# A change to a kernel

A Trainium2 kernel in raw Bass. Each change is traced through the code before it is run; then its result is given, and at the end why.

## The inputs

From the reference program:

~~~python
kernel_name = 'mk_dlrm_tower_d1_rec_r8_c3a659'
~~~

The reference program's inputs, by name, type and shape:

~~~text
dense_ctx: float32 [2048, 16]
ids: int32 [2048, 39]
tbl_0: float32 [1000, 16]
tbl_1: float32 [1250, 16]
tbl_2: float32 [12500, 16]
tbl_3: float32 [12500, 16]
tbl_4: float32 [125000, 16]
tbl_5: float32 [125000, 16]
tbl_6: float32 [1000, 16]
tbl_7: float32 [1000, 16]
tbl_8: float32 [1000, 16]
tbl_9: float32 [125000, 16]
tbl_10: float32 [125000, 16]
tbl_11: float32 [1250, 16]
tbl_12: float32 [1000, 16]
tbl_13: float32 [12500, 16]
tbl_14: float32 [1250, 16]
tbl_15: float32 [1250, 16]
tbl_16: float32 [12500, 16]
tbl_17: float32 [1000, 16]
tbl_18: float32 [1250, 16]
tbl_19: float32 [125000, 16]
tbl_20: float32 [1250, 16]
tbl_21: float32 [1000, 16]
tbl_22: float32 [125000, 16]
tbl_23: float32 [1000, 16]
tbl_24: float32 [125000, 16]
tbl_25: float32 [1000, 16]
tbl_26: float32 [1250, 16]
tbl_27: float32 [1000, 16]
tbl_28: float32 [1250, 16]
tbl_29: float32 [1250, 16]
tbl_30: float32 [1000, 16]
tbl_31: float32 [12500, 16]
tbl_32: float32 [125000, 16]
tbl_33: float32 [1250, 16]
tbl_34: float32 [125000, 16]
tbl_35: float32 [1250, 16]
tbl_36: float32 [1250, 16]
tbl_37: float32 [1000, 16]
tbl_38: float32 [1250, 16]
W_top1: float32 [272, 512]
b_top1: float32 [512]
W_top2: float32 [512, 256]
b_top2: float32 [256]
W_top3: float32 [256, 1]
L0_rec_W0: float32 [1521, 128]
L0_rec_W1: float32 [4992, 128]
~~~

## The kernel

This version passes the check below. Lines that stand in the diff are not repeated here, as marked.

~~~python
import numpy as np
import concourse.bass as bass
from concourse import mybir
from contextlib import ExitStack
F32, F32R, BF16, I32 = mybir.dt.float32, mybir.dt.float32r, mybir.dt.bfloat16, mybir.dt.int32
ACT, ALU = mybir.ActivationFunctionType, mybir.AluOpType
BATCH, FIELDS, DIM = 2048, 39, 16
OUT = 128
DENSE, HID1, HID2 = 16, 512, 256
P = 128
TILE = 128
SUPER = 256
CHUNK = 32
COLS = CHUNK * DIM
N_SUPER = BATCH // SUPER
CHUNKS = SUPER // CHUNK
TILE_CHUNKS = TILE // CHUNK
PARTS = 3
ROWS = PARTS * FIELDS
ROTATIONS = ((0, 1, 6, 31, 0), (0, 2, 12, 23, 13), (0, 3, 7, 22, 0))
SLOTS = 5
SLOT_DMAS = [16 * sum(r[u] > 0 for r in ROTATIONS) for u in range(SLOTS)]
SLOT_PAIRS = ((0, 1), (0, 2), (1, 2), (0, 3), (1, 3), (2, 3), (0, 4))
GROUPS = len(SLOT_PAIRS)
LAST, LAST_ROWS = GROUPS - 1, 2 * FIELDS
WEIGHTS = GROUPS + 1
SUBS = COLS // P
# ... lines 28 to 34 stand in the diff
MOMENTS_AT = 3
TURN_X1_AT = 1
# ... lines 37 to 68 stand in the diff
            return ctx.enter_context(nc.sbuf_tensor(name, shape, dt))
        def sem(name):
            return ctx.enter_context(nc.semaphore(name))
        w0_high = sb("w0_high", [ROWS, WEIGHTS, OUT], F32R)
        w0_low = sb("w0_low", [ROWS, WEIGHTS, OUT], F32R)
        w1_sb = sb("w1_sb", [OUT, FIELDS, OUT])
        top1a_sb = sb("top1a_sb", [P, 2, HID1])
        top2_sb = sb("top2_sb", [P, HID1 // P, HID2])
# ... lines 77 to 97 stand in the diff
        x1_turned = sb("x1_turned", [OUT, COLS])
        x1_sb = sb("x1_sb", [P, 2, SUBS * OUT])
        diag = sb("diag", [P, 2, SUBS, SUB_SAMPLES, MOMENTS])
        moments = sb("moments", [OUT, 2, MOMENTS, TILE])
        res_sb = sb("res_sb", [P, 2, SUPER])
        hid1_sb = sb("hid1_sb", [P, HID1 // P, SUPER])
        hid2_sb = sb("hid2_sb", [P, HID2 // P, SUPER])
        y_sb = sb("y_sb", [1, SUPER])
        waited = sb("waited", [1, 2])
        scratch = moments[:ROWS, 0].rearrange("p m b -> p (m b)")
# ... lines 108 to 113 stand in the diff
        cin2_ps = ctx.enter_context(nc.psum_tensor("cin2_ps", [OUT, TILE], F32))
# ... lines 115 to 136 stand in the diff
        cin1_done, x1_turn, x1_done = sem("cin1_done"), sem("x1_turn"), sem("x1_done")
        diag_sel, diag_done = sem("diag_sel"), sem("diag_done")
        mom_sum, mom_done = sem("mom_sum"), sem("mom_done")
        cin2_sum, res_done = sem("cin2_sum"), sem("res_done")
        hid1_sum, hid1_done = sem("hid1_sum"), sem("hid1_done")
        hid2_sum, hid2_done = sem("hid2_sum"), sem("hid2_done")
        y_sum, y_done, y_stored = sem("y_sum"), sem("y_done"), sem("y_stored")
        def at_least(eng, semaphore, value):
            if not isinstance(value, int) or value > 0:
                eng.wait_ge(semaphore, value)
        def over_superblocks(eng, one):
            one(0)
            with eng.Fori(1, N_SUPER - 1) as sb_i:
                one(sb_i)
# ... lines 151 to 156 stand in the diff
            if isinstance(s, int) and s == 0:
                return None
            return TOP_AT_LAST.get((k, g)) if is_last(s) else TOP_AT.get((k, g))
# ... lines 160 to 168 stand in the diff
                    for j in range(PARTS):
# ... lines 170 to 185 stand in the diff
            sp.dma_start(w1_sb[:, :, :], w1).then_inc(w1_loaded, 16)
            for dst, src in ((top1a_sb, w_top1a), (top2_sb, w_top2), (top3_sb, w_top3),
                             (bias1_sb, b_top1), (bias2_sb, b_top2)):
# ... lines 189 to 197 stand in the diff
                             y_sb[:, :]).then_inc(y_stored, 16)
            rotate(0, 0)
            rotate(1, 1)
            def superblock(s):
# ... lines 202 to 210 stand in the diff
            store_y(N_SUPER - 1)
            sp.wait_ge(y_stored, 16 * N_SUPER)
        @block.gpsimd
        def _(pool):
            nc.gpsimd.memset(diag[:, 0], 0.0).then_inc(ones_ready, 1)
            nc.gpsimd.memset(diag[:, 1], 0.0).then_inc(ones_ready, 1)
            def superblock(s, b):
                for t in range(2):
                    for f in range(FIELDS):
                        pool.indirect_dma_start(
                            out=emb[:, b, t, f * DIM:(f + 1) * DIM], out_offset=None, in_=tables[f],
                            in_offset=bass.IndirectOffsetOnAxis(ap=idx_sb[:, b, t, f:f + 1], axis=0),
                        ).then_inc(gathered[t], 16)
            def before_next(s):
# ... lines 225 to 231 stand in the diff
            pool.wait_ge(waited_ready, 1)
            pool.wait_ge(idx_ready, 1)
            superblock(0, 0)
            before_next(0)
            with pool.Fori(0, N_SUPER // 2 - 1) as pair:
                superblock(2 * pair + 1, 1)
                before_next(2 * pair + 1)
                superblock(2 * pair + 2, 0)
                before_next(2 * pair + 2)
# ... lines 241 to 267 stand in the diff
                at_least(act, pairs_used, n + 1 - GROUPS)
                nc.scalar.copy(pairs_high[:, g, :], pairs[:, bp, :]).then_inc(pairs_rounded, 1)
            def store_cin1(c, k):
                act.wait_ge(pairs_used, GROUPS * (c + 1))
                at_least(act, x1_turn, c)
                nc.scalar.copy(x1_turned[:, :], cin1_ps[k % 2][:, :]).then_inc(cin1_done, 1)
            def store_x1(c, k):
                act.wait_ge(x1_turn, c + 1)
                at_least(act, mom_sum, SUBS * (c - 1))
                nc.scalar.copy(x1_sb[:, k % 2, :], x1_ps[:, :]).then_inc(x1_done, 1)
            def store_moments(c, k, j):
                act.wait_ge(mom_sum, SUBS * c + j + 1)
                first = (k % TILE_CHUNKS * SUBS + j) * SUB_SAMPLES
                nc.scalar.copy(moments[:, k // TILE_CHUNKS, :, first:first + SUB_SAMPLES],
                               mom_ps[j % 2][:, :MOM].rearrange("p (b m) -> p m b", m=MOMENTS)).then_inc(mom_done, 1)
            def store_sums(s, t):
                act.wait_ge(mom_done, SUBS * TILE_CHUNKS * (2 * s + t + 1))
                nc.scalar.copy(res_sb[:, 0, t * TILE:(t + 1) * TILE], moments[:, t, FIELDS, :]).then_inc(res_done, 1)
            def store_cin2(s, t):
                act.wait_ge(cin2_sum, 2 * s + t + 1)
                nc.scalar.copy(res_sb[:, 1, t * TILE:(t + 1) * TILE], cin2_ps[:, :]).then_inc(res_done, 1)
            def hidden1(s, half, sums):
                act.wait_ge(hid1_sum, 2 * s + half + 1)
                for j in range(2):
                    o = 2 * half + j
                    nc.scalar.activation(hid1_sb[:, o, :], sums[j], ACT.Relu,
                                         bias=bias1_sb[:, o:o + 1]).then_inc(hid1_done, 1)
            def hidden2(s, sums):
                act.wait_ge(hid2_sum, s + 1)
                for j in range(HID2 // P):
                    nc.scalar.activation(hid2_sb[:, j, :], sums[j], ACT.Relu,
                                         bias=bias2_sb[:, j:j + 1]).then_inc(hid2_done, 1)
            def store_result(s):
                act.wait_ge(y_sum, s + 1)
                at_least(act, y_stored, 16 * s)
                nc.scalar.copy(y_sb[:, :], top_ps[0:1, 0, :]).then_inc(y_done, 1)
            TOP_STEPS = [lambda s: hidden1(s, 0, top_halves), lambda s: hidden1(s, 1, top_halves),
                         lambda s: hidden2(s, top_halves), store_result]
            def superblock(s):
                first = isinstance(s, int) and s == 0
# ... lines 308 to 314 stand in the diff
                    if before:
# ... lines 316 to 338 stand in the diff
                        store_sums(s - 1, 1)
                        store_cin2(s - 1, 1)
                    if k == 2 * TILE_CHUNKS - 1:
                        store_sums(s, 0)
                        store_cin2(s, 0)
            act.wait_ge(dense_loaded, 32)
            nc.scalar.copy(dense_parts[:, 0, :], dense_raw).then_inc(dense_split, 1)
            act.wait_ge(dense_split, 2)
            nc.scalar.copy(dense_parts[:, 1, :], dense_rest).then_inc(dense_split, 1)
            act.wait_ge(w0_ready, 1)
# ... lines 349 to 362 stand in the diff
            over_superblocks(act, superblock)
            c = N_SUPER * CHUNKS - 1
            store_cin1(c, CHUNKS - 1)
            store_x1(c, CHUNKS - 1)
            for j in range(SUBS):
                store_moments(c, CHUNKS - 1, j)
            store_sums(N_SUPER - 1, 1)
            store_cin2(N_SUPER - 1, 1)
            hidden1(N_SUPER - 1, 0, end_hidden1[:2])
            hidden1(N_SUPER - 1, 1, end_hidden1[2:])
            hidden2(N_SUPER - 1, end_hidden2)
# ... lines 374 to 395 stand in the diff
                dve.wait_ge(pairs_rounded, n + 1)
                at_least(dve, pairs_used, n + 1 - GROUPS)
                nc.vector.tensor_tensor(pairs_low[:r, g, :], pairs[:r, bp, :], pairs_high[:r, g, :].bitcast(F32),
                                        ALU.subtract).then_inc(pairs_split, 1)
            def fill_diagonal(c, k):
                dve.wait_ge(diag_sel, c + 1)
                at_least(dve, mom_sum, SUBS * (c - 1))
                fields = misc_ps[:, :SUBS * FIELDS].rearrange("p (j m) -> p j m", m=FIELDS)
                shape = [P, SUBS, SUB_SAMPLES, FIELDS]
                nc.vector.tensor_tensor(
                    diag[:, k % 2, :, :, 0:FIELDS], fields.unsqueeze(2).to_broadcast(shape),
                    mask_sb[:, :].unsqueeze(1).unsqueeze(3).to_broadcast(shape), ALU.mult,
                ).then_inc(diag_done, 1)
            def take_indices(s, b):
                nc.vector.tensor_copy(idx_sb[:, b], ids_sb[:, bass.ds(2 * s, 2), :]).then_inc(idx_ready, 1)
            dve.wait_ge(ids_loaded, 16)
# ... lines 412 to 418 stand in the diff
            dve.wait_ge(dense_split, 1)
            nc.vector.tensor_tensor(dense_rest, dense_raw, dense_parts[:, 0, :], ALU.subtract).then_inc(dense_split, 1)
            dve.wait_ge(dense_split, 3)
            nc.vector.tensor_tensor(dense_parts[:, 2, :], dense_rest, dense_parts[:, 1, :], ALU.subtract).then_inc(dense_split, 1)
            dve.wait_ge(pair_loaded, 16)
            nc.vector.tensor_tensor(w0_sb[:, :, :], pair_raw[:, :, 0, :], pair_raw[:, :, 1, :], ALU.add).then_inc(w0_ready, 1)
# ... lines 425 to 437 stand in the diff
                        if g >= LOW_LAG:
# ... lines 439 to 450 stand in the diff
                        take_indices(s + 2, s % 2)
            over_superblocks(dve, superblock)
            for g in range(GROUPS - LOW_LAG, GROUPS):
                low_pairs(N_SUPER * CHUNKS - 1, CHUNKS - 1, g)
# ... lines 455 to 476 stand in the diff
                if g == 0:
                    at_least(pe, cin1_done, c - 1)
                if g == LAST:
                    mm(cin1_ps[k % 2][:, :], w0_low[:, LAST, :], pairs_high[:, g, :], start=False, stop=False)
                    pe.wait_ge(high_copied, 16 * (c + 1))
                    last = mm(cin1_ps[k % 2][:, :], w0_low[:, LAST + 1, :], pairs_low[:, g, :], start=False, stop=True)
                else:
                    mm(cin1_ps[k % 2][:, :], w0_high[:, g, :], pairs_high[:, g, :], start=(g == 0), stop=False)
                    mm(cin1_ps[k % 2][:, :], w0_low[:, g, :], pairs_high[:, g, :], start=False, stop=False)
                    last = mm(cin1_ps[k % 2][:, :], w0_high[:, g, :], pairs_low[:, g, :], start=False, stop=False)
                last.then_inc(pairs_used, 1)
            def turn_x1(c):
                pe.wait_ge(cin1_done, c + 1)
# ... lines 490 to 496 stand in the diff
                    pe.wait_ge(x1_done, c + 1)
                    pe.wait_ge(diag_done, c + 1)
                at_least(pe, mom_done, SUBS * c + j - 1)
                mm(mom_ps[j % 2][:, :MOM], x1_sb[:, k % 2, j * OUT:(j + 1) * OUT], diag[:, k % 2, j, :, :],
                   start=True, stop=True).then_inc(mom_sum, 1)
            def cin2(s, t, fields):
                for m in fields:
                    if m == 0:
                        pe.wait_ge(mom_done, SUBS * TILE_CHUNKS * (2 * s + t + 1))
                        at_least(pe, res_done, 2 * (2 * s + t))
                    last = mm(cin2_ps[:, :], w1_sb[:, m, :], moments[:, t, m, :], start=(m == 0), stop=(m == FIELDS - 1))
                    if m == FIELDS - 1:
                        last.then_inc(cin2_sum, 1)
            def hidden1(s, half):
                if half:
                    pe.wait_ge(hid1_done, 4 * s + 2)
                else:
                    pe.wait_ge(res_done, 4 * (s + 1))
                    at_least(pe, y_done, s)
                for j in range(2):
                    o = (2 * half + j) * P
                    for i in range(2):
                        mm(top_ps[:, j, :], top1a_sb[:, i, o:o + P], res_sb[:, i, :], start=(i == 0), stop=False)
                    last = mm(top_ps[:, j, :], dense_sb[:, BATCH + o:BATCH + o + P],
                              dense_sb[:, bass.ds(s * SUPER, SUPER)], start=False, stop=True)
                last.then_inc(hid1_sum, 1)
            def hidden2(s):
                pe.wait_ge(hid1_done, 4 * (s + 1))
                for j in range(HID2 // P):
                    for i in range(HID1 // P):
                        last = mm(top_ps[:, j, :], top2_sb[:, i, j * P:(j + 1) * P], hid1_sb[:, i, :],
                                  start=(i == 0), stop=(i == HID1 // P - 1))
                last.then_inc(hid2_sum, 1)
            def result(s):
                pe.wait_ge(hid2_done, 2 * (s + 1))
                for i in range(HID2 // P):
                    last = mm(top_ps[0:1, 0, :], top3_sb[:, i:i + 1], hid2_sb[:, i, :],
# ... lines 534 to 547 stand in the diff
            pe.wait_ge(top_loaded, 5 * 16)
            pe.wait_ge(dense_ready, 2 * 16 * len(DENSE_PAIRS))
            def shared_use(s, k, use):
                first, last = isinstance(s, int) and s == 0, is_last(s)
                uses = [u for _, u in shared_uses(k, first, last)]
                c = CHUNKS * s + k
# ... lines 554 to 578 stand in the diff
                    c = CHUNKS * s + k
                    before = not (first and k == 0)
                    uses = dict(shared_uses(k, first, is_last(s)))
                    for g in range(GROUPS):
                        if g in uses:
                            shared_use(s, k, uses[g])
                        cin1(c, k, g)
                        if g == TURN_X1_AT and before:
                            turn_x1(c - 1)
                        if g >= MOMENTS_AT and before:
                            sum_moments(c - 1, (k - 1) % CHUNKS, g - MOMENTS_AT)
                        slot = (k % TILE_CHUNKS - 1) * GROUPS + g - CIN2_AT
                        if slot >= 0 and not (first and k < TILE_CHUNKS):
                            fields = range(slot * CIN2_STEP, min(FIELDS, (slot + 1) * CIN2_STEP))
                            if k < TILE_CHUNKS:
                                cin2(s - 1, 1, fields)
                            else:
                                cin2(s, 0, fields)
                        if top_step(s, k, g) is not None:
                            TOP_STEPS[top_step(s, k, g)](s - 1)
            over_superblocks(pe, superblock)
            c = N_SUPER * CHUNKS - 1
            turn_x1(c)
            for j in range(SUBS):
                sum_moments(c, CHUNKS - 1, j)
            end = N_SUPER - 1
            pe.wait_ge(y_done, end)
            for o in range(HID1 // P):
                mm(end_hidden1[o], dense_sb[:, BATCH + o * P:BATCH + (o + 1) * P],
                   dense_sb[:, end * SUPER:BATCH], start=True, stop=False)
            cin2(end, 1, range(FIELDS))
            for i in range(2):
                pe.wait_ge(res_done, 4 * end + 3 + i)
                for o in range(HID1 // P):
                    last = mm(end_hidden1[o], top1a_sb[:, i, o * P:(o + 1) * P], res_sb[:, i, :],
                              start=False, stop=(i == 1))
                    if i == 1 and o % 2:
                        last.then_inc(hid1_sum, 1)
            for i in range(HID1 // P):
                pe.wait_ge(hid1_done, 4 * end + i + 1)
                for j in range(HID2 // P):
                    last = mm(end_hidden2[j], top2_sb[:, i, j * P:(j + 1) * P], hid1_sb[:, i, :],
# ... lines 621 to 629 stand in the diff
    a, b = np.array(SLOT_PAIRS).T
    first, second = turn[:, a], turn[:, b]
    repeated = np.where(j == PARTS - 1, ROTATIONS[1][SLOTS - 1], second[:, LAST])
    x = (m[:, None] + np.c_[first, first[:, LAST]]) % FIELDS
    y = (m[:, None] + np.c_[second, repeated]) % FIELDS
    return x * FIELDS + y, y * FIELDS + x, x == y
def kernel(**inputs):
    import concourse.bacc as bacc
    from concourse.bass_utils import run_bass_kernel_spmd
    a = {k: np.ascontiguousarray(v) for k, v in inputs.items()}
    w0, rows = a["L0_rec_W0"], pair_rows()
    pair_w = np.stack([w0[rows[0]], w0[rows[1]]], axis=2)
    pair_w[rows[2], 1] = 0
    arrays = {
        "dense_t": a["dense_ctx"].T,
        "ids": np.pad(a["ids"], ((0, SUPER), (0, 0))).reshape(-1, TILE, FIELDS).transpose(1, 0, 2),
        **{f"tbl_{f}": a[f"tbl_{f}"] for f in range(FIELDS)},
        "pair_w": pair_w,
        "w1": a["L0_rec_W1"].reshape(FIELDS, OUT, OUT).transpose(1, 0, 2),
        "w_top1a": a["W_top1"][:2 * P].reshape(2, P, HID1).transpose(1, 0, 2),
        "w_top1b": a["W_top1"][2 * P:],
        "b_top1": a["b_top1"].reshape(HID1 // P, P).T,
# ... lines 652 to 658 stand in the diff
    arrays = {f"in_{k}": np.ascontiguousarray(v) for k, v in arrays.items()}
    nc = bacc.Bacc("TRN2", target_bir_lowering=False, num_devices=1)
    ap = {k[3:]: nc.dram_tensor(k, v.shape, mybir.dt.from_np(v.dtype), kind="ExternalInput").ap()
          for k, v in arrays.items()}
# ... lines 663 to 668 stand in the diff
~~~

## The check

Each version is built for the chip and then run in the instruction-level simulator with its race detector on. The run must end, and the outputs must be finite and agree with the reference within bounds. A version can fail by a data race, a semaphore race, a deadlock, NaN or inf, wrong values, a read of memory that it has not written, or a refusal by the build. The simulator fills memory that was never written with NaN and refuses most reads of bytes that still belong to an earlier tile.

## Change 1, to the kernel above

~~~diff
--- before.py
+++ after.py
@@ -28,7 +28,8 @@
 SUB_SAMPLES = P // DIM
 DENSE_PAIRS = ((0, 0), (0, 1), (1, 0), (0, 2), (2, 0), (1, 1), (1, 2), (2, 1))
 MOMENTS = FIELDS + 1
-TURN = DIM // 2
+TURN = 4
+QUARTERS = DIM // TURN
 PAIR_BUFS = 4
 HIGH_AHEAD = 4
 LOW_LAG = 2
@@ -37,32 +38,33 @@
 DIAG_AT, DIAG_EARLY = 6, 4
 TOP_AT = {(4, 1): 0, (4, 4): 1, (CHUNKS, 1): 2, (CHUNKS, 5): 3}
 TOP_AT_LAST = {(4, 1): 0, (4, 4): 1, (6, 1): 2, (6, 5): 3}
+TURNS_AT = 3
+REPEAT_AT = 6
 CIN2_AT = 1
 CIN2_STEP = -(-FIELDS // (GROUPS * (TILE_CHUNKS - 1) - CIN2_AT))
 GATHERED = FIELDS * 16
 def in_first_tile(k, start):
     return start and k < TILE_CHUNKS
-def split_at(k, start, what):
-    if in_first_tile(k, start):
-        steps = {"high": (2, 0), "rest": (2, 5), "middle": (2, 3), "low": (3, 1)}
-    else:
-        steps = {"high": (1, 3), "rest": (2, 1), "middle": (1, 5), "low": (2, 3)}
-    chunk, group = steps[what]
-    return group if k % TILE_CHUNKS == chunk else None
 def shared_uses(k, start, last):
     at = k % TILE_CHUNKS
     if in_first_tile(k, start):
-        uses = {2: [(1, "diag")], 3: [(0, "turn0"), (1, "turn1"), (2, "base1"), (3, "diag"), (5, "base2")]}.get(at)
-    else:
-        uses = {2: [(0, "diag"), (3, "turn0"), (5, "turn1"), (6, "base2")]}.get(at)
-    uses = uses or [(1, "diag"), (4, "base2")]
+        if at == 3:
+            return [(0, "turn0"), (1, "turn1"), (2, "turn2"), (3, "turn3"), (4, "diag")]
+    elif at == 2:
+        turns = [] if last and k >= TILE_CHUNKS else [(g, f"turn{g - TURNS_AT}") for g in range(TURNS_AT, GROUPS)]
+        return [(0, "diag")] + turns
+    return [(1, "diag")]
+def taken(k, g, start, last):
+    quarter = g - (3 if in_first_tile(k, start) else 0)
+    return quarter if k % TILE_CHUNKS == 2 and 0 <= quarter < QUARTERS and not (last and k >= TILE_CHUNKS) else None
+def rotated(k, start, last):
     if last and k >= CHUNKS - 2:
-        uses = [u for u in uses if "base" not in u[1]]
-    if last and k >= TILE_CHUNKS:
-        uses = [u for u in uses if "turn" not in u[1]]
-    return uses
+        return []
+    if in_first_tile(k, start) and k >= 2:
+        return [[], [1, 2]][k - 2]
+    return [2]
 def tower(nc, dense_t, ids, tables, pair_w, w1, w_top1a, w_top1b, b_top1, w_top2, b_top2, w_top3,
-          select_const, ident_const, mask_const, out):
+          ident_const, mask_const, out):
     ctx = ExitStack()
     with ctx:
         def sb(name, shape, dt=F32):
@@ -77,21 +79,15 @@
         top3_sb = sb("top3_sb", [P, HID2 // P])
         bias1_sb = sb("bias1_sb", [P, HID1 // P])
         bias2_sb = sb("bias2_sb", [P, HID2 // P])
-        dense_parts = sb("dense_parts", [DENSE, PARTS, BATCH + HID1], BF16)
         dense_sb = sb("dense_sb", [P, BATCH + HID1], BF16)
-        select_raw = sb("select_raw", [ROWS, ROWS])
-        select_sb = sb("select_sb", [ROWS, ROWS], BF16)
-        ident_raw = sb("ident_raw", [P, P])
-        ident_sb = sb("ident_sb", [P, P], BF16)
-        ident_f32 = ident_raw
+        ident_sb = sb("ident_sb", [P, P])
         mask_sb = sb("mask_sb", [P, SUB_SAMPLES])
         ids_sb = sb("ids_sb", [P, 2 * N_SUPER + 2, FIELDS], I32)
         idx_sb = sb("idx_sb", [P, 2, 2, FIELDS], I32)
         emb = sb("emb", [P, 2, 2, FIELDS * DIM])
-        rest = sb("rest", [P, FIELDS * DIM])
-        parts = sb("parts", [P, PARTS, FIELDS * DIM], BF16)
-        cols = sb("cols", [ROWS, 2, TILE * DIM], BF16)
-        slots = sb("slots", [ROWS, 2, SLOTS, COLS])
+        rows = sb("rows", [P, DIM, PARTS, FIELDS])
+        cols = sb("cols", [ROWS, 2, TILE * DIM])
+        slots = sb("slots", [ROWS, 2, SLOTS - 1, COLS])
         pairs = sb("pairs", [ROWS, PAIR_BUFS, COLS])
         pairs_high = sb("pairs_high", [ROWS, GROUPS, COLS], F32R)
         pairs_low = sb("pairs_low", [ROWS, GROUPS, COLS], F32R)
@@ -108,6 +104,8 @@
         pair_raw = scratch[:, :WEIGHTS * 2 * OUT].rearrange("p (g x o) -> p g x o", g=WEIGHTS, x=2)
         dense_raw, dense_rest = (moments[:DENSE, 1].rearrange("p m b -> p (m b)")[:, i * (BATCH + HID1):
                                  (i + 1) * (BATCH + HID1)] for i in range(2))
+        dense_parts = cols[:DENSE].rearrange("p t c -> p (t c)").bitcast(BF16)[:, :PARTS * (BATCH + HID1)].rearrange(
+            "p (a c) -> p a c", a=PARTS)
         w0_sb = scratch[:, WEIGHTS * 2 * OUT:WEIGHTS * 3 * OUT].rearrange("p (g o) -> p g o", g=WEIGHTS)
         cin1_ps = [ctx.enter_context(nc.psum_tensor(f"cin1_ps{i}", [OUT, COLS], F32)) for i in range(2)]
         x1_ps = ctx.enter_context(nc.psum_tensor("x1_ps", [P, SUBS * OUT], F32))
@@ -115,22 +113,21 @@
         mom_ps = [ctx.enter_context(nc.psum_tensor(f"mom_ps{i}", [P, 512], F32)) for i in range(2)]
         misc_ps = ctx.enter_context(nc.psum_tensor("misc_ps", [P, 512], F32))
         top_ps = ctx.enter_context(nc.psum_tensor("top_ps", [P, 2, SUPER], F32))
-        turn_ps = misc_ps[:, :].bitcast(BF16).rearrange("p (d b) -> p d b", b=TILE)
+        turn_ps = misc_ps[:, :].rearrange("p (d b) -> p d b", b=TILE)
         MOM = SUB_SAMPLES * MOMENTS
         top_halves = [top_ps[:, j, :] for j in range(2)]
         end_hidden1 = [top_ps[:, 0, :], cin1_ps[0][:, :SUPER], cin1_ps[1][:, :SUPER], x1_ps[:, :SUPER]]
         end_hidden2 = [mom[:, :SUPER] for mom in mom_ps]
         ids_loaded, idx_ready = sem("ids_loaded"), sem("idx_ready")
         gathered = [sem(f"gathered{t}") for t in range(2)]
-        sel_loaded, pair_loaded, w1_loaded, top_loaded = (
-            sem("sel_loaded"), sem("pair_loaded"), sem("w1_loaded"), sem("top_loaded"))
+        const_loaded, pair_loaded, w1_loaded, top_loaded = (
+            sem("const_loaded"), sem("pair_loaded"), sem("w1_loaded"), sem("top_loaded"))
         waited_ready = sem("waited_ready")
         dense_loaded, dense_split, dense_ready = sem("dense_loaded"), sem("dense_split"), sem("dense_ready")
-        const_ready, ones_ready, w0_ready = sem("const_ready"), sem("ones_ready"), sem("w0_ready")
-        high_done, rest_done, middle_done, split_done = (
-            sem("high_done"), sem("rest_done"), sem("middle_done"), sem("split_done"))
+        ones_ready, w0_ready = sem("ones_ready"), sem("w0_ready")
+        rows_done = sem("rows_done")
         turned, cols_done = sem("turned"), sem("cols_done")
-        base_sel, base_done, base_repeated = sem("base_sel"), sem("base_done"), sem("base_repeated")
+        base_repeated = sem("base_repeated")
         slot_loaded = [[sem(f"slot_loaded{b}_{u}") for u in range(SLOTS)] for b in range(2)]
         pairs_done, pairs_used = sem("pairs_done"), sem("pairs_used")
         pairs_rounded, pairs_split, high_copied = sem("pairs_rounded"), sem("pairs_split"), sem("high_copied")
@@ -151,6 +148,11 @@
             one(N_SUPER - 1)
         def is_last(s):
             return isinstance(s, int) and s == N_SUPER - 1
+        def base_of(k):
+            first = k % TILE_CHUNKS * COLS
+            return cols[:, k // TILE_CHUNKS % 2, first:first + COLS]
+        def cols_of(s, k):
+            return QUARTERS * (2 * s + k // TILE_CHUNKS + 1)
         def chunk_range(s):
             return range(0 if isinstance(s, int) and s == 0 else 1, CHUNKS if is_last(s) else CHUNKS + 1)
         def top_step(s, k, g):
@@ -160,9 +162,10 @@
         block = ctx.enter_context(nc.Block())
         @block.sync
         def _(sp):
-            def rotate(c, k):
-                sp.wait_ge(base_done, c + 1)
-                b = k % 2
+            def rotate(s, k):
+                c, b = CHUNKS * s + k, k % 2
+                sp.wait_ge(cols_done, cols_of(s, k))
+                at_least(sp, pairs_done, GROUPS * (c - 1))
                 for u in range(1, SLOTS):
                     if u == SLOTS - 1:
                         sp.wait_ge(base_repeated, c + 1)
@@ -170,16 +173,15 @@
                         r = ROTATIONS[j][u]
                         if r == 0:
                             continue
-                        sp.dma_start(slots[j * FIELDS:(j + 1) * FIELDS, b, u, :],
-                                     slots[r:r + FIELDS, b, 0, :]).then_inc(slot_loaded[b][u], 16)
+                        sp.dma_start(slots[j * FIELDS:(j + 1) * FIELDS, b, u - 1, :],
+                                     base_of(k)[r:r + FIELDS, :]).then_inc(slot_loaded[b][u], 16)
             def repeat_high(c):
                 sp.wait_ge(pairs_rounded, GROUPS * (c + 1))
                 sp.dma_start(pairs_low[LAST_ROWS:ROWS, LAST, :].bitcast(F32),
                              pairs_high[FIELDS:LAST_ROWS, LAST, :].bitcast(F32)).then_inc(high_copied, 16)
             sp.dma_start(ids_sb[:, :, :], ids).then_inc(ids_loaded, 16)
-            sp.dma_start(select_raw[:, :], select_const).then_inc(sel_loaded, 16)
-            sp.dma_start(ident_raw[:, :], ident_const).then_inc(sel_loaded, 16)
-            sp.dma_start(mask_sb[:, :], mask_const).then_inc(sel_loaded, 16)
+            sp.dma_start(ident_sb[:, :], ident_const).then_inc(const_loaded, 16)
+            sp.dma_start(mask_sb[:, :], mask_const).then_inc(const_loaded, 16)
             sp.dma_start(pair_raw[:, :, :, :], pair_w).then_inc(pair_loaded, 16)
             sp.dma_start(dense_raw[:, :BATCH], dense_t).then_inc(dense_loaded, 16)
             sp.dma_start(dense_raw[:, BATCH:], w_top1b).then_inc(dense_loaded, 16)
@@ -189,9 +191,9 @@
                 sp.dma_start(dst.ap(), src).then_inc(top_loaded, 16)
             sp.wait_ge(dense_split, 4)
             for i, (part, weight_part) in enumerate(DENSE_PAIRS):
-                rows = dense_sb[i * DENSE:(i + 1) * DENSE, :]
-                sp.dma_start(rows[:, :BATCH], dense_parts[:, part, :BATCH]).then_inc(dense_ready, 16)
-                sp.dma_start(rows[:, BATCH:], dense_parts[:, weight_part, BATCH:]).then_inc(dense_ready, 16)
+                block_rows = dense_sb[i * DENSE:(i + 1) * DENSE, :]
+                sp.dma_start(block_rows[:, :BATCH], dense_parts[:, part, :BATCH]).then_inc(dense_ready, 16)
+                sp.dma_start(block_rows[:, BATCH:], dense_parts[:, weight_part, BATCH:]).then_inc(dense_ready, 16)
             def store_y(s):
                 at_least(sp, y_done, s + 1)
                 sp.dma_start(out[bass.ds(s * SUPER, SUPER), :].rearrange("b o -> o b"),
@@ -202,9 +204,8 @@
                 start = isinstance(s, int) and s == 0
                 for k in chunk_range(s):
                     repeat_high(CHUNKS * s + k)
-                    for use in dict(shared_uses(k, start, is_last(s))).values():
-                        if "base" in use:
-                            rotate(CHUNKS * s + k + int(use[-1]), k + int(use[-1]))
+                    for ahead in rotated(k, start, is_last(s)):
+                        rotate(s, k + ahead)
                 if not start:
                     store_y(s - 1)
             over_superblocks(sp, superblock)
@@ -225,7 +226,7 @@
                 for t in range(2):
                     pool.wait_ge(gathered[t], GATHERED * (s + 1))
                 pool.wait_ge(idx_ready, s + 2)
-                at_least(pool, rest_done, 2 * s)
+                at_least(pool, rows_done, 2 * QUARTERS * s)
                 pool.wait_ge(waited_ready, s + 1)
                 nc.gpsimd.tensor_tensor(waited[:, 1:2], waited[:, 0:1], waited[:, 0:1], ALU.add).then_inc(waited_ready, 1)
             nc.gpsimd.memset(waited[:, :], 0.0).then_inc(waited_ready, 1)
@@ -241,27 +242,22 @@
             superblock(N_SUPER - 1, 1)
         @block.scalar
         def _(act):
-            act.wait_ge(sel_loaded, 48)
-            nc.scalar.copy(select_sb[:, :], select_raw[:, :]).then_inc(const_ready, 1)
-            nc.scalar.copy(ident_sb[:, :], ident_raw[:, :]).then_inc(const_ready, 1)
-            def high_part(s, t):
+            def repeat_rows(s, t, quarter):
                 act.wait_ge(gathered[t], GATHERED * (s + 1))
-                at_least(act, turned, 2 * (2 * s + t))
-                nc.scalar.copy(parts[:, 0, :], emb[:, s % 2, t, :]).then_inc(high_done, 1)
-            def middle_part(s, t):
-                act.wait_ge(rest_done, 2 * s + t + 1)
-                nc.scalar.copy(parts[:, 1, :], rest[:, :]).then_inc(middle_done, 1)
-            def store_cols(s, t, half):
-                act.wait_ge(turned, 2 * (2 * s + t) + half + 1)
-                dst = cols[:, t, :].rearrange("p (b d) -> p b d", d=DIM)[:, :, half * TURN:(half + 1) * TURN]
+                at_least(act, turned, QUARTERS * (2 * s + t - 1) + quarter + 1)
+                by_dim = emb[:, s % 2, t, :].rearrange("p (m d) -> p d m", d=DIM)[:, quarter * TURN:(quarter + 1) * TURN]
+                nc.scalar.copy(rows[:, quarter * TURN:(quarter + 1) * TURN],
+                               by_dim.unsqueeze(2).to_broadcast([P, TURN, PARTS, FIELDS])).then_inc(rows_done, 1)
+            def store_cols(s, t, quarter):
+                tile = 2 * s + t
+                act.wait_ge(turned, QUARTERS * tile + quarter + 1)
+                at_least(act, pairs_done, GROUPS * TILE_CHUNKS * (tile - 1))
+                dst = cols[:, t, :].rearrange("p (b d) -> p b d", d=DIM)[:, :, quarter * TURN:(quarter + 1) * TURN]
                 nc.scalar.copy(dst, turn_ps[:ROWS].rearrange("p d b -> p b d")).then_inc(cols_done, 1)
-            def store_base(c, k):
-                act.wait_ge(base_sel, c + 1)
-                at_least(act, pairs_done, GROUPS * (c - 1))
-                nc.scalar.copy(slots[:, k % 2, 0, :], misc_ps[:ROWS, :]).then_inc(base_done, 1)
-            def repeat_base(c, k):
-                act.wait_ge(base_done, c + 1)
-                nc.scalar.copy(slots[:, k % 2, SLOTS - 1, :], slots[:, k % 2, 0, :]).then_inc(base_repeated, 1)
+            def repeat_base(s, k):
+                act.wait_ge(cols_done, cols_of(s, k))
+                at_least(act, pairs_done, GROUPS * (CHUNKS * s + k - 1))
+                nc.scalar.copy(slots[:, k % 2, SLOTS - 2, :], base_of(k)).then_inc(base_repeated, 1)
             def round_pairs(c, k, g):
                 n, bp = GROUPS * c + g, (GROUPS * k + g) % PAIR_BUFS
                 act.wait_ge(pairs_done, n + 1)
@@ -308,7 +304,6 @@
                 for k in chunk_range(s):
                     c = CHUNKS * s + k
                     before = not (first and k == 0)
-                    split = not (is_last(s) and k >= TILE_CHUNKS)
                     s_t, t = s + (k // TILE_CHUNKS + 1) // 2, (k // TILE_CHUNKS + 1) % 2
                     uses = dict(shared_uses(k, first, is_last(s)))
                     k1 = (k - 1) % CHUNKS
@@ -316,23 +311,21 @@
                         store_cin1(c - 1, k1)
                     for g in range(GROUPS):
                         use = uses.get(g)
-                        if use in ("base1", "base2"):
-                            store_base(c + int(use[-1]), k + int(use[-1]))
-                        elif use in ("turn0", "turn1"):
+                        if use and "turn" in use:
                             store_cols(s_t, t, int(use[-1]))
                         ka, ga = divmod(GROUPS * k + g + HIGH_AHEAD, GROUPS)
                         if not (is_last(s) and ka == CHUNKS):
                             round_pairs(CHUNKS * s + ka, ka, ga)
-                        if use in ("base1", "base2"):
-                            repeat_base(c + int(use[-1]), k + int(use[-1]))
+                        if g == REPEAT_AT:
+                            for ahead in rotated(k, first, is_last(s)):
+                                repeat_base(s, k + ahead)
                         if g == TURN_X1_AT and before:
                             store_x1(c - 1, k1)
+                        quarter = taken(k, g, first, is_last(s))
+                        if quarter is not None:
+                            repeat_rows(s_t, t, quarter)
                         if g >= MOMENTS_AT and before:
                             store_moments(c - 1, k1, g - MOMENTS_AT)
-                        if split and g == split_at(k, first, "high"):
-                            high_part(s_t, t)
-                        if split and g == split_at(k, first, "middle"):
-                            middle_part(s_t, t)
                         if top_step(s, k, g) is not None:
                             TOP_STEPS[top_step(s, k, g)](s - 1)
                     if k == TILE_CHUNKS - 1 and not first:
@@ -349,14 +342,13 @@
             nc.scalar.copy(w0_high[:, :, :], w0_sb[:, :, :]).then_inc(w0_ready, 1)
             act.wait_ge(w0_ready, 3)
             nc.scalar.copy(w0_low[:LAST_ROWS, LAST:, :], w0_high[:LAST_ROWS, LAST:, :]).then_inc(w0_ready, 1)
-            high_part(0, 0)
-            middle_part(0, 0)
-            store_cols(0, 0, 0)
-            store_cols(0, 0, 1)
-            store_base(0, 0)
+            for quarter in range(QUARTERS):
+                repeat_rows(0, 0, quarter)
+            act.wait_ge(dense_ready, 2 * 16 * len(DENSE_PAIRS))
+            for quarter in range(QUARTERS):
+                store_cols(0, 0, quarter)
             repeat_base(0, 0)
-            store_base(1, 1)
-            repeat_base(1, 1)
+            repeat_base(0, 1)
             for g in range(HIGH_AHEAD):
                 round_pairs(0, 0, g)
             act.wait_ge(top_loaded, 5 * 16)
@@ -374,22 +366,17 @@
             store_result(N_SUPER - 1)
         @block.vector
         def _(dve):
-            def rest_part(s, t):
-                dve.wait_ge(high_done, 2 * s + t + 1)
-                nc.vector.tensor_tensor(rest[:, :], emb[:, s % 2, t, :], parts[:, 0, :], ALU.subtract).then_inc(rest_done, 1)
-            def low_part(s, t):
-                dve.wait_ge(middle_done, 2 * s + t + 1)
-                nc.vector.tensor_tensor(parts[:, 2, :], rest[:, :], parts[:, 1, :], ALU.subtract).then_inc(split_done, 1)
             def multiply(s, k, g):
                 c = CHUNKS * s + k
                 n, nk = GROUPS * c + g, GROUPS * k + g
                 a, b = SLOT_PAIRS[g]
+                slot = [base_of(k)] + [slots[:, k % 2, u, :] for u in range(SLOTS - 1)]
                 if g == 0:
-                    dve.wait_ge(base_done, c + 1)
+                    dve.wait_ge(cols_done, cols_of(s, k))
                 if a == 0:
                     dve.wait_ge(slot_loaded[k % 2][b], SLOT_DMAS[b] * (CHUNKS // 2 * s + k // 2 + 1))
                 at_least(dve, pairs_split, n + 1 - PAIR_BUFS)
-                nc.vector.tensor_tensor(pairs[:, nk % PAIR_BUFS, :], slots[:, k % 2, a, :], slots[:, k % 2, b, :],
+                nc.vector.tensor_tensor(pairs[:, nk % PAIR_BUFS, :], slot[a], slot[b],
                                         ALU.mult).then_inc(pairs_done, 1)
             def low_pairs(c, k, g):
                 n, bp, r = GROUPS * c + g, (GROUPS * k + g) % PAIR_BUFS, LAST_ROWS if g == LAST else ROWS
@@ -412,7 +399,7 @@
             take_indices(0, 0)
             take_indices(1, 1)
             dve.wait_ge(ones_ready, 2)
-            dve.wait_ge(sel_loaded, 48)
+            dve.wait_ge(const_loaded, 32)
             for b in range(2):
                 nc.vector.tensor_copy(diag[:, b, :, :, FIELDS],
                                       mask_sb[:, :].unsqueeze(1).to_broadcast([P, SUBS, SUB_SAMPLES])).then_inc(ones_ready, 1)
@@ -425,13 +412,9 @@
             dve.wait_ge(w0_ready, 2)
             nc.vector.tensor_tensor(w0_low[:, :, :], w0_sb[:, :, :], w0_high[:, :, :].bitcast(F32),
                                     ALU.subtract).then_inc(w0_ready, 1)
-            rest_part(0, 0)
-            low_part(0, 0)
             def superblock(s):
                 first = isinstance(s, int) and s == 0
                 for k in chunk_range(s):
-                    split = not (is_last(s) and k >= TILE_CHUNKS)
-                    s_t, t = s + (k // TILE_CHUNKS + 1) // 2, (k // TILE_CHUNKS + 1) % 2
                     c = CHUNKS * s + k
                     for g in range(GROUPS):
                         multiply(s, k, g)
@@ -439,12 +422,8 @@
                             low_pairs(c, k, g - LOW_LAG)
                         elif not (first and k == 0):
                             low_pairs(c - 1, (k - 1) % CHUNKS, GROUPS + g - LOW_LAG)
-                        if split and g == split_at(k, first, "rest"):
-                            rest_part(s_t, t)
                         if g == (DIAG_EARLY if k % TILE_CHUNKS == 2 else DIAG_AT):
                             fill_diagonal(c, k)
-                        if split and g == split_at(k, first, "low"):
-                            low_part(s_t, t)
                     if k == 3 and not is_last(s):
                         for tile in range(2):
                             dve.wait_ge(gathered[tile], GATHERED * (s + 1))
@@ -455,22 +434,16 @@
         @block.tensor
         def _(pe):
             mm = nc.tensor.matmul
-            def turn(s, t, half):
-                pe.wait_ge(split_done, 2 * s + t + 1)
-                by_dim = parts[:, :, :].rearrange("p a (m d) -> p d (a m)", d=DIM)
+            def turn(tile, quarter):
+                pe.wait_ge(rows_done, QUARTERS * tile + quarter + 1)
                 for i in range(TURN):
-                    last = nc.tensor.transpose(turn_ps[:ROWS, i, :], by_dim[:, half * TURN + i, :], ident_sb[:, :])
+                    last = nc.tensor.transpose(turn_ps[:ROWS, i, :],
+                                               rows[:, quarter * TURN + i].rearrange("p a m -> p (a m)"), ident_sb[:, :])
                 last.then_inc(turned, 1)
-            def column_range(k):
-                first = k % TILE_CHUNKS * COLS
-                return cols[:, k // TILE_CHUNKS % 2, first:first + COLS]
-            def select_base(c, k):
-                mm(misc_ps[:ROWS, :], select_sb[:, :], column_range(k),
-                   start=True, stop=True).then_inc(base_sel, 1)
-            def select_diagonal(k):
+            def turn_diagonal(k):
                 for j in range(SUBS):
-                    last = mm(misc_ps[:, j * FIELDS:(j + 1) * FIELDS], column_range(k)[:, j * P:(j + 1) * P],
-                              select_sb[:, 0:FIELDS], start=True, stop=True)
+                    last = nc.tensor.transpose(misc_ps[:, j * FIELDS:(j + 1) * FIELDS],
+                                               base_of(k)[:FIELDS, j * P:(j + 1) * P], ident_sb[:FIELDS, :FIELDS])
                 last.then_inc(diag_sel, 1)
             def cin1(c, k, g):
                 pe.wait_ge(pairs_split, GROUPS * c + g + 1)
@@ -490,7 +463,7 @@
                 at_least(pe, x1_done, c)
                 for j in range(SUBS):
                     last = nc.tensor.transpose(x1_ps[:, j * OUT:(j + 1) * OUT], x1_turned[:, j * P:(j + 1) * P],
-                                               ident_f32[:, :])
+                                               ident_sb[:, :])
                 last.then_inc(x1_turn, 1)
             def sum_moments(c, k, j):
                 if j == 0:
@@ -534,14 +507,10 @@
                               start=(i == 0), stop=(i == HID2 // P - 1))
                 last.then_inc(y_sum, 1)
             TOP_STEPS = [lambda s: hidden1(s, 0), lambda s: hidden1(s, 1), hidden2, result]
-            pe.wait_ge(const_ready, 2)
-            turn(0, 0, 0)
-            pe.wait_ge(cols_done, 1)
-            turn(0, 0, 1)
-            pe.wait_ge(cols_done, 2)
-            select_base(0, 0)
-            pe.wait_ge(base_done, 1)
-            select_base(1, 1)
+            pe.wait_ge(const_loaded, 32)
+            for quarter in range(QUARTERS):
+                at_least(pe, cols_done, quarter)
+                turn(0, quarter)
             pe.wait_ge(w0_ready, 4)
             pe.wait_ge(ones_ready, 4)
             pe.wait_ge(w1_loaded, 16)
@@ -554,25 +523,17 @@
                 if use != uses[0]:
                     prior, kp = uses[uses.index(use) - 1], k
                 elif first and k == 0:
-                    prior, kp = "base2", -1
+                    prior, kp = "turn3", -1
                 else:
                     prior, kp = shared_uses((k - 1) % CHUNKS, first, last and k > 0)[-1][1], k - 1
-                if "base" in prior:
-                    pe.wait_ge(base_done, c - k + kp + int(prior[-1]) + 1)
-                elif prior == "diag":
+                if prior == "diag":
                     pe.wait_ge(diag_done, c - k + kp + 1)
                 else:
-                    pe.wait_ge(cols_done, 2 * (2 * s + kp // TILE_CHUNKS + 1) + int(prior[-1]) + 1)
-                if "base" in use:
-                    ahead = k + int(use[-1])
-                    if ahead % TILE_CHUNKS == 0:
-                        pe.wait_ge(cols_done, 2 * (2 * s + ahead // TILE_CHUNKS + 1))
-                    select_base(c - k + ahead, ahead % CHUNKS)
-                elif use == "diag":
-                    select_diagonal(k)
+                    pe.wait_ge(cols_done, QUARTERS * (2 * s + kp // TILE_CHUNKS + 1) + int(prior[-1]) + 1)
+                if use == "diag":
+                    turn_diagonal(k)
                 else:
-                    tile = k // TILE_CHUNKS + 1
-                    turn(s + tile // 2, tile % 2, int(use[-1]))
+                    turn(2 * s + k // TILE_CHUNKS + 1, int(use[-1]))
             def superblock(s):
                 first = isinstance(s, int) and s == 0
                 for k in chunk_range(s):
@@ -621,9 +582,6 @@
                               start=(i == 0), stop=(i == HID1 // P - 1))
             last.then_inc(hid2_sum, 1)
             result(end)
-def select_constant():
-    rows = np.arange(ROWS) % FIELDS
-    return (rows[:, None] == rows[None, :]).astype(np.float32)
 def pair_rows():
     j, m = np.divmod(np.arange(ROWS), FIELDS)
     turn = np.array(ROTATIONS)[j]
@@ -652,7 +610,6 @@
         "w_top2": a["W_top2"].reshape(HID1 // P, P, HID2).transpose(1, 0, 2),
         "b_top2": a["b_top2"].reshape(HID2 // P, P).T,
         "w_top3": a["W_top3"][:, 0].reshape(HID2 // P, P).T,
-        "select_const": select_constant(),
         "ident_const": np.eye(P, dtype=np.float32),
         "mask_const": (np.arange(P)[:, None] // DIM == np.arange(SUB_SAMPLES)).astype(np.float32),
     }
@@ -663,6 +620,6 @@
     out = nc.dram_tensor("out_y", (BATCH, 1), F32, kind="ExternalOutput").ap()
     tower(nc, ap["dense_t"], ap["ids"], [ap[f"tbl_{f}"] for f in range(FIELDS)], ap["pair_w"], ap["w1"],
           ap["w_top1a"], ap["w_top1b"], ap["b_top1"], ap["w_top2"], ap["b_top2"], ap["w_top3"],
-          ap["select_const"], ap["ident_const"], ap["mask_const"], out)
+          ap["ident_const"], ap["mask_const"], out)
     r = run_bass_kernel_spmd(nc, [arrays], core_ids=[0])
     return r.results[0]["out_y"]
~~~

### Trace

1. The diff, hunk by hunk.
- Constants: `TURN` 8 to 4, `QUARTERS` = 4; `split_at` goes, `shared_uses` loses its "base" uses, `taken` and `rotated` are new.
- SBUF: `dense_parts`, select tiles, `rest` and `parts` go; `rows` comes; `cols` becomes fp32, `slots` loses one slot, `ident_sb` becomes fp32.
- Views: `dense_parts` now lies over `cols[:DENSE]`; `turn_ps` is fp32 in `misc_ps`.
- Semaphores: `const_loaded` and `rows_done` come; `sel_loaded`, `const_ready`, `high_done`, `rest_done`, `middle_done`, `split_done`, `base_sel` and `base_done` go.
- Helpers `base_of`, `cols_of`.
- SP: `rotate(c, k)` becomes `rotate(s, k)`; constant loads; the superblock calls `rotate(s, k + ahead)`.
- Pool: the wait moves to `rows_done`.
- ACT: `repeat_rows`, `store_cols` by quarter, `repeat_base(s, k)`; new prologue.
- DVE: split steps go; `multiply` reads `base_of(k)`.
- PE: `turn(tile, quarter)`, `turn_diagonal`, new prior waits.
- Host: the select constant goes.

2. Shapes and space. `cols` is 2·2048·4 = 16384 B a partition; the BF16 view needs 3·2560·2 = 15360 B, so it fits. `rows` adds 7488 B and `cols` 8192 B, against 15360 + 2496 + 3744 + 4096 B removed from `dense_parts`, `rest`, `parts` and `slots`, so SBUF shrinks. `turn_ps` is 4·128·4 = 2048 B, one PSUM bank, which the Trainium skill gives as the limit of one matmul's output.

3. Operands. `turn` transposes `rows[:, d]` as [128, 117] into [117, 128] with a 128-wide identity; `turn_diagonal` takes [39, 128] into [128, 39] with `ident_sb[:FIELDS, :FIELDS]`. Input and output are fp32, as the skill's rule that a transpose writes the input dtype asks. The copy in `repeat_rows` is [128, 4, 3, 39] on both sides. A rotation reads at most rows 31..69 of 117.

4. Does `store_cols` overwrite `dense_parts` while the DMAs still read it? ACT has `act.wait_ge(dense_ready, 2 * 16 * len(DENSE_PAIRS))`, that is 256 = 16 DMAs of 16, before the first `store_cols`. All must have landed, so it does not.

5. Prologue on PE and ACT. `repeat_rows(0, 0, q)` raises `rows_done` to 4; its `turned` wait is -3..0 and is skipped. PE: `turn(0, 0)` needs `rows_done` 1, then each later quarter needs `cols_done` = 1, 2, 3. ACT's `store_cols(0, 0, q)` needs `turned` q+1. This chain ends with `cols_done` = 4. Chunks 0 to 3 are then in `cols[:, 0]`.

6. Do later tiles overwrite `cols` too early? `store_cols` waits `GROUPS * TILE_CHUNKS * (tile - 1)`: tile 2 waits 28, all products of tile 0. Its diagonal transposes precede tile 2's turns on PE, and the skill states that PE matmuls finish in program order; `diag_done` is awaited in between besides. Closed by that wait.

7. Pool reuse of `emb`: before gathering s+1 into the buffer of s-1 it needs tiles up to 2s-1 consumed, 2s tiles of 4 increments, 8s. `2 * QUARTERS * s` is 8s.

8. SP rotations, first trips. The changed definition is:
`def rotate(s, k):` with `c, b = CHUNKS * s + k, k % 2` and `sp.wait_ge(cols_done, cols_of(s, k))`.
Which arguments does the prologue pass? The printed kernel has, between the two SP hunks, `rotate(0, 0)` and `rotate(1, 1)`. The hunk before ends at `y_stored, 16)`'s preceding line, and the next begins inside `superblock`, at `start = isinstance(s, int) and s == 0`. Neither touches those two calls. Under the old signature `rotate(1, 1)` meant chunk 1; now it means superblock 1, chunk 1.

9. `rotate(0, 0)`: c = 0, `cols_of(0, 0)` = 4, met by step 5; `pairs_done` threshold -7 is skipped; `base_repeated` 1 is met by ACT's `repeat_base(0, 0)`. Its 10 DMAs load the slots of chunk 0 (b = 0).

10. `rotate(1, 1)`: c = 9, b = 1. `cols_of(1, 1)` = 4·(2 + 0 + 1) = 12. SP stops at `cols_done` ≥ 12, with 4 reached. Even past that, `pairs_done` ≥ 7·8 = 56 would follow. Can `cols_done` reach 12 without SP? Eight is reached only by the turns of tile 1, placed in chunk 3 (`if at == 3`), and 12 only in chunk 6 of superblock 0.

11. Can the other engines get to chunk 3? DVE `multiply(0, 1, 0)` has a = 0, b = 1 and waits `slot_loaded[1][1]` ≥ 48·(0 + 0 + 1) = 48. Only `rotate` with odd k raises that semaphore, and SP has issued none. DVE stops with 7 products. Earlier still, PE's `cin1(0, 0, LAST)` waits `high_copied` ≥ 16, raised only by SP's `repeat_high(0)`, which stands behind the blocked call. ACT's `round_pairs` for chunk 1 group 0 waits `pairs_done` 8 at chunk 0, group 3, and never gets it.

12. Is there any other issuer? ACT's correct pair `repeat_base(0, 0)`, `repeat_base(0, 1)` copies one slot and raises only `base_repeated`; it does not touch `slot_loaded`. The loop `for ahead in rotated(...)` lies inside `superblock`, after the prologue in SP's order. A cycle stands: SP needs tile 2's columns, ACT and PE need chunk 1, DVE needs SP.

13. Remaining places. The superblock's `rotate(s, k + ahead)` matches the new signature: k = 0 gives chunk 2, k = 1 gives 3, k = 3 gives 4 and 5. `repeat_base` follows the same list. PE's prior for k = 0 is `turn3` at kp = -1, waiting 4·0 + 4 = 4, which is met. The diagonal at chunk 3 waits `cols_done` 8 through its prior `turn3`. `const_loaded` 32 is two DMAs. No fault here.

14. Weighing. Before the block only chunk 0's work runs, and its accesses are ordered by `cols_done`, `slot_loaded` and `base_repeated`; no race or unwritten read was found there. The stale call `rotate(1, 1)` is reached on every schedule, and its wait for 12 cannot be met. The forecast is a deadlock, with SP on `cols_done`, DVE on `slot_loaded[1][1]`, PE on `high_copied` and ACT on `pairs_done`.

Verdict before the run: it deadlocks (chance of passing: 3 in 100).

### Result

The version deadlocked.

~~~text
DeadlockException: Deadlock detected!
simulate(): machine quiescent with 40 timeline(s) still parked — deadlock:
  core 0 I-1544: parked on SemWait { wait: SyncWait { sync_type: semaphore, id: 128, ant_name: Some("pairs_done"), wait_mode: sem_ge_imm, wait_value: Some(8), wait_reg: None }, receive_overhead_ns: 4 }
  core 0 I-3120: parked on SemWait { wait: SyncWait { sync_type: semaphore, id: 124, ant_name: Some("slot_loaded1_1"), wait_mode: sem_ge_imm, wait_value: Some(48), wait_reg: None }, receive_overhead_ns: 11 }
  core 0 I-4512: parked on SemWait { wait: SyncWait { sync_type: semaphore, id: 131, ant_name: Some("pairs_split"), wait_mode: sem_ge_imm, wait_value: Some(6), wait_reg: None }, receive_overhead_ns: 29 }
~~~

## Trying a fix

Steps 8 to 11 found it: stale `rotate(1, 1)` leaves DVE on `slot_loaded1_1` at 48 and ACT on `pairs_done` at 8. Step 11 misplaces PE: five low pairs are split, so `pairs_split` 6 stops it first. The message prints three of 40. Chunk 1 needs `rotate(0, 1)`.

~~~diff
--- before.py
+++ after.py
@@ -200,5 +200,5 @@
                              y_sb[:, :]).then_inc(y_stored, 16)
             rotate(0, 0)
-            rotate(1, 1)
+            rotate(0, 1)
             def superblock(s):
                 start = isinstance(s, int) and s == 0
~~~

`rotate(0, 1)` has c = 1, b = 1: it waits `cols_done` 4, skips `pairs_done` 0 and needs `base_repeated` 2, which `repeat_base(0, 1)` raises. Three DMAs bring `slot_loaded[1][1]` to 48. Chunk 4 needs only slots 1 to 3 before ACT repeats its last slot, so no second cycle appears there. No space or count changes. The remaining risk is a later race or deadlock which the early stop hid; later rotations and column waits were recounted and agree. Chance of passing: 91 in 100.

The patched version passed the check.

The pass confirms that the stale superblock argument was the fault, and that no later race or deadlock comes to light in the simulator once it is mended; the patched version was not run on a chip. The patch cures the fault: it adds no wait, and it gives up neither an overlap nor a part of the change. Giving `rotate` its old meaning would also serve, but would mean editing the loop's calls too.

## Why change 1 failed

The rule that decides comes from the code: a wait whose increments lie behind it, in work that cannot start until it ends, never ends. Before the change `rotate(1, 1)` meant chunk 1, and its wait on `base_done` was met by the prologue's own `select_base(1, 1)` and `store_base(1, 1)`. A chip would hang too; the Trainium skill's page on debugging hangs lists unsatisfiable semaphore waits as a cause (not run).

The trace in hindsight. Steps 8 and 10 decided it: the unchanged call and its wait for 12. Step 11 is false in "Earlier still, PE's `cin1(0, 0, LAST)` waits `high_copied` ≥ 16": PE never reaches `LAST`, and parks at group 5. Step 14 repeats this in "PE on `high_copied`". Their waits for DVE and ACT match the message. Step 14 is also too narrow in "only chunk 0's work runs": ACT's prologue call `repeat_base(0, 1)` fills a slot of chunk 1 as well, which does not touch the forecast.

To carry over. When a helper's parameter changes meaning, as here from chunk number to superblock, recompute the waits of every call the diff leaves alone, prologue calls included.
